# A change to a kernel

A Trainium2 kernel in raw Bass. Each change is traced through the code before it is run; then its result is given, and at the end why.

## The inputs

From the reference program:

~~~python
kernel_name = 'mk_seq_postln_d1_jaxref_r8_20844c'
_drawn_inputs = setup_inputs
def setup_inputs(seed: int=0):
    np.random.seed(seed)
    _w = jnp.asarray
    def _L0_attn_setup():
        import jax, jax.numpy as jnp
        import numpy as np
        HEADS = 16
        SEGS = 8
        def _rotate_half(x):
            x1, x2 = jnp.split(x, 2, axis=-1)
            return jnp.concatenate([-x2, x1], axis=-1)
        def _split_heads(t, h):
            b, n, dim = t.shape
            d = dim // h
            return t.reshape(b, n, h, d).transpose(0, 2, 1, 3).reshape(b * h, n, d)
        def _merge_heads(t, b, h):
            c, n, d = t.shape
            return t.reshape(b, h, n, d).transpose(0, 2, 1, 3).reshape(b, n, h * d)
        key = jax.random.key(seed)
        ks = jax.random.split(key, 5)
        b, n, dim = (2, 512, 128)
        x = jax.random.normal(ks[0], (b, n, dim), dtype=jnp.float32)
        w = lambda k: jax.random.normal(k, (dim, dim), dtype=jnp.float32) * 0.02
        return {'x': x, 'Wq': w(ks[1]), 'Wkv': w(ks[2]), 'Wo': w(ks[3]), 'bo': jnp.zeros((dim,), jnp.float32), 'Wo0': w(ks[4]), 'bo0': jnp.zeros((dim,), jnp.float32)}
    _L0_attn_in = _L0_attn_setup()
    def _L0_ffn_setup():
        import jax, jax.numpy as jnp
        import numpy as np
        B, S, H, F, E = (4, 256, 128, 512, 8)
        key = jax.random.key(seed)
        ks = jax.random.split(key, 8)
        s = 1.0 / np.sqrt(H)
        sf = 1.0 / np.sqrt(F)
        return {'x': jax.random.normal(ks[0], (B, S, H), jnp.float32), 'wr': jax.random.uniform(ks[1], (H, E), jnp.float32, -s, s), 'br': jax.random.uniform(ks[2], (E,), jnp.float32, -s, s), 'w1': jax.random.uniform(ks[3], (E, H, F), jnp.float32, -s, s), 'b1': jax.random.uniform(ks[4], (E, F), jnp.float32, -s, s), 'w2': jax.random.uniform(ks[5], (E, F, H), jnp.float32, -sf, sf), 'b2': jax.random.uniform(ks[6], (E, H), jnp.float32, -sf, sf)}
    _L0_ffn_in = _L0_ffn_setup()
    _d = {'L0_attn_x': _L0_attn_in['x'], 'L0_attn_Wq': _L0_attn_in['Wq'], 'L0_attn_Wkv': _L0_attn_in['Wkv'], 'L0_attn_Wo': _L0_attn_in['Wo'], 'L0_attn_bo': _L0_attn_in['bo'], 'L0_attn_Wo0': _L0_attn_in['Wo0'], 'L0_attn_bo0': _L0_attn_in['bo0'], 'L0_ffn_wr': _L0_ffn_in['wr'], 'L0_ffn_br': _L0_ffn_in['br'], 'L0_ffn_w1': _L0_ffn_in['w1'], 'L0_ffn_b1': _L0_ffn_in['b1'], 'L0_ffn_w2': _L0_ffn_in['w2'], 'L0_ffn_b2': _L0_ffn_in['b2']}
    _x0 = _d['L0_attn_x']
    _d['L0_attn_x'] = jax.random.normal(jax.random.fold_in(jax.random.key(seed), 1), (32, 256, 128), dtype=_x0.dtype)
    del _x0
    return _d
def setup_inputs(seed=0):
    import zlib
    import numpy as np
    out = dict(_drawn_inputs(seed))
    spreads = {'L0_attn_bo': (0.0, 0.1), 'L0_attn_bo0': (0.0, 0.1)}
    factors = {'L0_attn_Wq': 8.0,
     'L0_attn_Wkv': 2.697,
     'L0_attn_Wo': 2.929,
     'L0_attn_Wo0': 5.347,
     'L0_ffn_b1': 3.136}
    for name, (base, spread) in spreads.items():
        noise = np.random.default_rng([zlib.crc32(name.encode()), seed]).standard_normal(out[name].shape)
        drawn = base * np.exp(spread * noise) if base else spread * noise
        out[name] = jnp.asarray(drawn.astype(out[name].dtype))
    for name, factor in factors.items():
        out[name] = (out[name] * factor).astype(out[name].dtype)
    return out
~~~

## The kernel

This version passes the check below. Parts that the changes do not touch are left out, as marked.

~~~python
from contextlib import ExitStack
import numpy as np
import concourse.bass as bass
from concourse import mybir
F32 = mybir.dt.float32
BF16 = mybir.dt.bfloat16
I32 = mybir.dt.int32
ACT = mybir.ActivationFunctionType
ALU = mybir.AluOpType
AX = mybir.AxisListType
P = 128
BATCHES, SEQ, DIM = 32, 256, 128
HEADS, HD = 16, 8
SEG = 32
WIN = 2 * SEG
UNITS = BATCHES * SEQ // P
TOKENS = BATCHES * SEQ
EXPERTS, FF = 8, 512
CH = FF // P
ROW = DIM + 4
# ... lines 21 to 23 left out
MASKED = -1e30
EPS = 1e-5
SCALE = float(HD) ** -0.5
CF = {}
CB = {}
def _layout(table, widths):
    at = 0
    for name, w in widths:
# ... lines 32 to 38 stand in the diff
    f = np.zeros((P, NF), np.float32)
    b = np.zeros((P, NB), np.float32)
    def put(a, table, name, v):
        lo, hi = table[name]
        a[:, lo:hi] = np.broadcast_to(v, (P, hi - lo))
    p = np.arange(P)
    put(f, CF, "ident", np.eye(P))
    inv_freq = (np.float32(1.0) / np.float32(10000.0) ** (np.arange(0, HD, 2, dtype=np.float32) / np.float32(HD)))
    angle = np.arange(SEQ, dtype=np.float32)[:, None] * inv_freq.astype(np.float32)[None, :]
# ... lines 48 to 61 stand in the diff
    put(f, CF, "first", REGION * np.arange(8)[None])
    put(f, CF, "part", p[:, None])
    put(f, CF, "half", -0.5)
    put(f, CF, "upto", 128.0 * np.arange(64)[None])
    e = np.arange(8)
# ... lines 67 to 84 stand in the diff
    return f, b.astype(mybir.dt.np(BF16))
def layer(nc, x, wq, wkv, wo, bo, wo0, bo0, wr, br, w1, b1, w2, b2, cf, cb, out):
    ctx = ExitStack()
    with ctx:
        def sb(name, shape, dt=F32):
            return ctx.enter_context(nc.sbuf_tensor(name, shape, dt))
        def psum(name, shape):
            return ctx.enter_context(nc.psum_tensor(name, shape, F32))
        def sem(name):
            return ctx.enter_context(nc.semaphore(name))
        routed = nc.dram_tensor("routed_rows", [EXPERTS * REGION + P, ROW], F32).ap()
        x_rows = x.rearrange("b (c p) d -> b p c d", p=P)
# ... lines 97 to 103 stand in the diff
        w2_sb = sb("w2_sb", [P, EXPERTS * CH * P])
        bias_in = sb("bias_in", [EXPERTS, FF + P])
        bias_rest = sb("bias_rest", [EXPERTS, 2, FF + P])
        bias_part = sb("bias_part", [EXPERTS, 3, FF + P], BF16)
        bias3 = sb("bias3", [3, EXPERTS, FF + P], BF16)
        def cfs(name, rows=P):
            lo, hi = CF[name]
            return cf_sb[0:rows, lo:hi]
        def cbs(name, rows=P):
            lo, hi = CB[name]
            return cb_sb[0:rows, lo:hi]
        ident, ident_b = cfs("ident"), cbs("ident")
        mask = cbs("mask").rearrange("p (c n) -> p c n", c=2)
        pick = cbs("pick", 96).rearrange("p (c n) -> p c n", c=2)
        x_in = sb("x_in", [P, 2, 2, P])
        x_bias = sb("x_bias", [P, 4, P])
        xT = sb("xT", [P, 2, SEQ])
# ... lines 121 to 129 stand in the diff
        max_part = sb("max_part", [96, 2, P], BF16)
        prob = sb("prob", [P, 2, 1024])
        prob_t = sb("prob_t", [P, 2, 1024])
        tree = sb("tree", [P, 32, 16])
        tree2 = sb("tree2", [P, 32, 8])
        tree3 = sb("tree3", [P, 32, 4])
# ... lines 136 to 143 stand in the diff
        mean_part = sb("mean_part", [P, 2, 1])
        row = sb("row", [P, 4, ROW])
        x1T = sb("x1T", [P, 2, P])
# ... lines 147 to 169 left out
        S = psum("S", [P, 4, 512])
        O = psum("O", [P, 2, 512])
        B6 = psum("B6", [P, 512])
        B7 = psum("B7", [P, 512])
        weights_in, experts_in, biases_in, bias_parts_in = sem("weights_in"), sem("experts_in"), sem("biases_in"), sem("bias_parts_in")
# ... lines 175 to 184 stand in the diff
        shifted, prob_ready, prob_t_ready = sem("shifted"), sem("prob_ready"), sem("prob_t_ready")
        tree_step, key_sum_ready, total_made, inverse_ready, inverse_wide, inverse_copied = (
            sem(n) for n in ("tree_step", "key_sum_ready", "total_made", "inverse_ready", "inverse_wide", "inverse_copied"))
        values_made, headed_ready = sem("values_made"), sem("headed_ready")
        attn_made, resid_ready, stats_ready, mv_ready, veps_ready, inv_ready, rstd_ready = (
            sem(n) for n in ("attn_made", "resid_ready", "stats_ready", "mv_ready", "veps_ready", "inv_ready", "rstd_ready"))
        row_ready, x1T_made, x1T_ready, route_made = sem("row_ready"), sem("x1T_made"), sem("x1T_ready"), sem("route_made")
        score_ready, top_ready, at_top_ready, keyed_ready, ktop_ready, chosen_ready = (
            sem(n) for n in ("score_ready", "top_ready", "at_top_ready", "keyed_ready", "ktop_ready", "chosen_ready"))
        rank_made, place8_ready, place_prod_ready, place_ready, place_i_ready, base_ready = (
            sem(n) for n in ("rank_made", "place8_ready", "place_prod_ready", "place_ready", "place_i_ready", "base_ready"))
# ... lines 196 to 201 left out
        sum2_ready, stats2_ready, mv2_ready, veps2_ready, rstd2_ready, done_ready, token_ready = (
            sem(n) for n in ("sum2_ready", "stats2_ready", "mv2_ready", "veps2_ready", "rstd2_ready", "done_ready", "token_ready"))
        tile_out = [sem(f"tile_out{i}") for i in range(RING)]
        WEIGHTS = 16 * 11
        def held(eng, count):
            return count if isinstance(count, int) else eng.compute_val(count)
# ... lines 208 to 219 stand in the diff
        def tile_loop(eng, slot):
            for t in range(2 * RING):
                slot(t, t // RING, t, t, t % RING)
            with eng.Fori(2, TILES // RING - 1) as r:
# ... lines 224 to 231 left out
        def _(sp):
# ... lines 233 to 242 left out
            sp.dma_start(bo_sb[:, 1], bo.partition_broadcast(P)).then_inc(weights_in, 16)
            sp.dma_start(bo_sb[SEG:P, 0], bo.partition_broadcast(P - SEG)).then_inc(weights_in, 16)
            sp.dma_start(bo_sb[0:SEG, 0], bo0.partition_broadcast(SEG)).then_inc(weights_in, 16)
            sp.dma_start(bias_in[:, 0:FF], b1).then_inc(biases_in, 16)
            sp.dma_start(bias_in[:, FF:], b2).then_inc(biases_in, 16)
# ... lines 248 to 254 stand in the diff
            def load(batch, par):
                sp.wait_ge(x_bias_ready, batch - 1)
# ... lines 257 to 266 stand in the diff
            sp.wait_ge(pads_out, 16 * (EXPERTS + 1))
            def slot(t, r, lo, hi, j):
                if lo >= RING:
                    sp.wait_ge(sum2_ready, t - (RING - 1))
                    sp.wait_ge(token_ready, t - (RING - 1))
                at = sp.value_load(tile_row_i[0:1, bass.ds(t, 1)], min_val=0, max_val=EXPERTS * REGION)
                sp.dma_start(rows_in[:, j], routed[bass.ds(at, P), :]).then_inc(rows_loaded[j], 16)
            tile_loop(sp, slot)
            for i in range(RING):
                sp.wait_ge(tile_out[i], 16 * (TILES // RING))
        @block.tensor
        def _(pe):
            def turn_x(batch, par):
                pe.wait_ge(x_loaded[par], (batch // 2 + 1) * 16 if isinstance(batch, int) else batch * 8 + (8 if par else 16))
# ... lines 281 to 290 stand in the diff
                    mm = pe.transpose(B6[:, pair * P:(pair + 1) * P],
# ... lines 292 to 317 stand in the diff
                c, par = j % 2, j // 2
                nv, nx, nq = b + j // 2 + 1, b + j // 2 + 2, b + (j + 3) // 2
                prep_v = j % 2 == 0 and hi // 2 + 1 < BATCHES
                prep_x = j % 2 == 0 and hi // 2 + 2 < BATCHES
# ... lines 322 to 364 stand in the diff
                    pe.wait_ge(prob_ready, k + 1)
# ... lines 366 to 372 stand in the diff
                if lo >= 4 and j % 2 == 0:
                    rank(b + j // 2 - 2)
                totals(k)
# ... lines 376 to 382 stand in the diff
                for i in range(2):
                    mm = pe.matmul(B7[:, P + 8 * i:P + 8 * i + 8], x1T[:, i], wr_sb[:, :], start=True, stop=True)
                mm.then_inc(route_made, 1)
# ... lines 386 to 394 left out
            def values(k, b, lo, j):
# ... lines 396 to 399 left out
                if lo >= 1:
                    pe.wait_ge(headed_ready, k)
                if j % 2 == 0:
                    pe.wait_ge(v_ready, batches)
# ... lines 404 to 425 stand in the diff
                both = chosen[:, :, :].rearrange("p a e -> p (a e)")
                pe.matmul(B7[:, 0:16], cbs("below"), both, start=True, stop=False, skip_group_check=True)
                pe.matmul(B7[:, 8:16], cbs("ones"), chosen[:, 0], start=False, stop=True, skip_group_check=True)
# ... lines 429 to 465 stand in the diff
            def turn_rows(t, r, tlo, j):
                pe.wait_ge(rows_loaded[j], r * 16 + 16)
# ... lines 468 to 510 left out
            tile_loop(pe, tile_slot)
# ... lines 512 to 541 stand in the diff
                                  AX.X, ALU.max).then_inc(max_ready, 1)
            def max_parts(k, c, m, j):
                dst = max_part[:, c].rearrange("m (s b i) -> m s b i", s=2, b=2)
                def by_segment(a):
                    return a[:, :].rearrange("m (s i) -> m s i", s=2)
# ... lines 547 to 553 stand in the diff
                dve.wait_ge(neg_ready, k + 1)
                dve.tensor_copy(dst[0:32], wide(neg_max)).then_inc(part1_ready, 1)
                if m is not None:
# ... lines 557 to 565 left out
            def invert(u):
                dve.wait_ge(total_made, u + 1)
                dve.reciprocal(inverse[:, :], B7[0:32, P:P + WIN]).then_inc(inverse_ready, 1)
# ... lines 569 to 577 stand in the diff
                return a[:, :].unsqueeze(2).to_broadcast([P, 2, 8])
# ... lines 579 to 588 left out
            def key_experts(m):
                dve.wait_ge(at_top_ready, m + 1)
                dve.tensor_tensor(keyed[:, :, :], at_top[:, :, :], both(cfs("rev")), ALU.mult).then_inc(keyed_ready, 1)
# ... lines 592 to 601 left out
            def deviation_parts(u, c):
                dve.wait_ge(resid_ready, u + 1)
                dve.bn_stats(stats[:, :], resid[:, c]).then_inc(stats_ready, 1)
            def deviation(u, c):
                settled(dve)
                dve.wait_ge(stats_ready, u + 1)
                dve.bn_aggr(mean_var[:, c], stats[:, :]).then_inc(mv_ready, 1)
# ... lines 609 to 631 left out
            def slot(k, b, lo, hi, j):
# ... lines 633 to 636 left out
                prep_x = j % 2 == 0 and hi // 2 + 2 < BATCHES
                prep_q = j % 2 == 1 and (hi + 3) // 2 < BATCHES
                m = b + j // 2 - 2 if lo >= 4 and j % 2 == 0 else None
                placed = b + j // 2 - 2 if lo >= 5 and j % 2 else None
                if placed is not None:
                    positions.sent = 16 * (placed // 2) if isinstance(k, int) else b * 8 - 16
# ... lines 643 to 682 stand in the diff
                for step in (add_score, top_score, find_top, key_experts, top_key, one_hot):
# ... lines 684 to 756 left out
        def _(act):
            def copy_xT(batch, par):
                act.wait_ge(xT_made, batch + 1)
# ... lines 760 to 775 stand in the diff
                               scale=SCALE).then_inc(prob_ready, 1)
            def copy_x1T(m, read):
# ... lines 778 to 784 stand in the diff
                    act.wait_ge(row_out[ring], sent)
# ... lines 786 to 792 stand in the diff
                prep_v = j % 2 == 0 and hi // 2 + 1 < BATCHES
                prep_x = j % 2 == 0 and hi // 2 + 2 < BATCHES
                prep_q = j % 2 == 1 and (hi + 3) // 2 < BATCHES
                if lo >= 4 and j % 2 == 0:
# ... lines 797 to 819 stand in the diff
            copy_x1T(UNITS // 2 - 2, None)
            normalise(UNITS - 1, 1, 3, 16 * ((UNITS - 1) // 4))
            copy_x1T(UNITS // 2 - 1, None)
# ... lines 823 to 838 left out
        def _(pool):
# ... lines 840 to 845 left out
            for i in range(4):
                nc.gpsimd.tensor_copy(row[:, i, DIM:DIM + 1], cfs("tok")[:, i:i + 1]).then_inc(token_set, 1)
# ... lines 848 to 858 stand in the diff
            def add_bias(batch, par, blo):
                pool.wait_ge(x_loaded[par], (batch // 2 + 1) * 16 if isinstance(batch, int) else batch * 8 + (8 if par else 16))
                if blo >= 2:
                    pool.wait_ge(resid_ready, add_bias.used)
                nc.gpsimd.tensor_tensor(x_bias[:, 2 * par:2 * par + 2], x_in[:, par], bo_sb[:, :, :], ALU.add).then_inc(x_bias_ready, 1)
            def sum_keys(u, c):
                src = prob[:, c].rearrange("p (g k) -> p g k", k=SEG)
                steps = [src, tree[:, :, :], tree2[:, :, :], tree3[:, :, :], tree4[:, :, :]]
                pool.wait_ge(prob_ready, u + 1)
                for n in range(4):
                    w = SEG >> (n + 1)
                    nc.gpsimd.tensor_tensor(steps[n + 1], steps[n][:, :, 0:w], steps[n][:, :, w:2 * w], ALU.add).then_inc(tree_step, 1)
                    pool.wait_ge(tree_step, u * 4 + n + 1)
                nc.gpsimd.tensor_tensor(key_sum[:, :].unsqueeze(2), tree4[:, :, 0:1], tree4[:, :, 1:2], ALU.add).then_inc(key_sum_ready, 1)
            def inverse_deviation(u, c):
                units = held(pool, u + 1)
                settled(pool)
                pool.wait_ge(mv_ready, units)
                nc.gpsimd.tensor_scalar(mean_neg[:, c], mean_var[:, c, 0:1], -1.0, 0.0, ALU.mult, ALU.add)
                nc.gpsimd.tensor_scalar(veps[:, :], mean_var[:, c, 1:2], 1.0, EPS, ALU.mult, ALU.add).then_inc(veps_ready, 1)
                pool.wait_ge(veps_ready, units)
                nc.gpsimd.tensor_tensor(rstd[:, c], veps[:, :], cfs("half"), ALU.pow).then_inc(inv_ready, 1)
                pool.wait_ge(inv_ready, units)
                nc.gpsimd.tensor_tensor(mean_part[:, c], mean_neg[:, c], rstd[:, c], ALU.mult).then_inc(rstd_ready, 1)
            def send(u, m, ring, ulo):
# ... lines 884 to 894 left out
                nc.gpsimd.indirect_dma_start(out=routed, out_offset=bass.IndirectOffsetOnAxis(ap=place_i[:, ring:ring + 1], axis=0),
                                             in_=row[:, ring], in_offset=None).then_inc(row_out[ring], 16)
            def slot(k, b, lo, hi, j):
                c = j % 2
                nv, nx, nq = b + j // 2 + 1, b + j // 2 + 2, b + (j + 3) // 2
# ... lines 900 to 928 stand in the diff
            for e in range(EXPERTS):
# ... lines 930 to 937 left out
                nc.gpsimd.tensor_tensor(rstd2[:, j % 2], veps2[:, :], cfs("half"), ALU.pow).then_inc(rstd2_ready, 1)
# ... lines 939 to 971 left out
~~~

## The check

Each version is built for the chip and then run in the instruction-level simulator with its race detector on. The run must end, and the outputs must be finite and agree with the reference within bounds. A version can fail by a data race, a semaphore race, a deadlock, NaN or inf, wrong values, a read of memory that it has not written, or a refusal by the build. The simulator fills memory that was never written with NaN and refuses most reads of bytes that still belong to an earlier tile.

## Change 1, to the kernel above

~~~diff
--- before.py
+++ after.py
@@ -32,7 +32,7 @@
         table[name] = (at, at + w)
         at += w
     return at
-NF = _layout(CF, [("ident", P), ("cos", SEQ), ("sin", SEQ), ("own8", 8), ("pairs", WIN), ("heads", 2 * P), ("tok", 4),
+NF = _layout(CF, [("ident", P), ("cos", SEQ), ("sin", SEQ), ("own2", 2), ("pairs", WIN), ("heads", 2 * P), ("tok", 4),
                   ("rev", 8), ("first", 8), ("part", 1), ("half", 1), ("upto", 64), ("before", 64), ("tile", TILES)])
 NB = _layout(CB, [("ident", P), ("mask", 2 * 512), ("pick", 2 * 512), ("below", P), ("ones", P)])
 def constants():
@@ -48,14 +48,14 @@
     angle = np.concatenate([angle, angle], axis=-1).astype(np.float32)
     d = p % HD
     put(f, CF, "cos", np.cos(angle)[:, d].T)
-    put(f, CF, "sin", (np.sin(angle)[:, d] * np.where(d < HD // 2, -1.0, 1.0)[None, :]).T)
-    put(f, CF, "own8", (p[:, None] // HD % 8 == np.arange(8)[None]))
+    put(f, CF, "sin", (np.sin(angle)[:, d] * np.where(d < HD // 2, 1.0, -1.0)[None, :]).T)
+    put(f, CF, "own2", (p[:, None] // HD % 2 == np.arange(2)[None]))
     c = np.arange(WIN)
     put(f, CF, "pairs", (p[:, None] // 64 == c[None] // 32) & (p[:, None] % 32 == c[None] % 32))
     heads = np.zeros((P, 2, P), np.float32)
     for n in range(32):
-        half, pair, h = n // 16, n // 8 % 2, n % 8
-        heads[n, pair, (half * 8 + h) * HD:(half * 8 + h + 1) * HD] = 1.0
+        pair, h = n // HEADS, n % HEADS
+        heads[n, pair, h * HD:(h + 1) * HD] = 1.0
     put(f, CF, "heads", heads.reshape(P, -1))
     put(f, CF, "tok", p[:, None] + P * np.arange(4)[None])
     put(f, CF, "rev", 8.0 - np.arange(8)[None])
@@ -67,18 +67,17 @@
     put(f, CF, "before", (e[None, :] <= e[:, None]).reshape(1, 64))
     put(f, CF, "tile", np.arange(TILES)[None])
     put(b, CB, "ident", np.eye(P))
-    mask = np.zeros((P, 2, 2, 8, SEG), np.float32)
+    mask = np.zeros((P, 2, HEADS, SEG), np.float32)
     block, query = p // SEG % 2, p % SEG
     key = np.arange(SEG)
     causal = (block[:, None] == 1) & (key[None, :] > query[:, None])
-    mask += np.where(causal, MASKED, 0.0)[:, None, None, None, :]
-    mask[:SEG, 0, 0] = MASKED
+    mask += np.where(causal, MASKED, 0.0)[:, None, None, :]
+    mask[:SEG, 0] = MASKED
     put(b, CB, "mask", mask.reshape(P, -1))
-    pick = np.zeros((4, 32, 2, 2, 8, SEG), np.float32)
-    for half in range(2):
-        for pair in range(2):
-            for h in range(8):
-                pick[:3, half * 16 + pair * 8 + h, half, pair, h] = 1.0
+    pick = np.zeros((4, 32, 2, HEADS, SEG), np.float32)
+    for pair in range(2):
+        for h in range(HEADS):
+            pick[:3, pair * HEADS + h, pair, h] = 1.0
     put(b, CB, "pick", pick.reshape(P, -1))
     put(b, CB, "below", p[:, None] < p[None, :])
     put(b, CB, "ones", 1.0)
@@ -97,7 +96,7 @@
         out_rows = out.rearrange("b n d -> (b n) d")
         cf_sb, cb_sb = sb("cf_sb", [P, NF]), sb("cb_sb", [P, NB], BF16)
         wq_sb, wkv_sb, wo_sb, wo0_sb = (sb(n, [P, P]) for n in ("wq_sb", "wkv_sb", "wo_sb", "wo0_sb"))
-        wq_rot, wkv_rot = sb("wq_rot", [P, P]), sb("wkv_rot", [P, P])
+        wo_own, wo0_own = sb("wo_own", [P, 2, P]), sb("wo0_own", [P, 2, P])
         wr_sb, br_sb = sb("wr_sb", [P, 8]), sb("br_sb", [P, 8])
         bo_sb = sb("bo_sb", [P, 2, P])
         w1_sb = sb("w1_sb", [P, EXPERTS * FF])
@@ -121,9 +120,9 @@
         k_cos, k_sin, q_cos, q_sin = (sb(n, [P, SEQ]) for n in ("k_cos", "k_sin", "q_cos", "q_sin"))
         qT = sb("qT", [P, 2, SEQ])
         kv_win = sb("kv_win", [P, 2, 8, 2, SEG])
-        k_own = sb("k_own", [P, 2, 8, SEQ])
-        V_STEP = 4 * P + HD
-        v_own = sb("v_own", [P, 2, 4 * V_STEP])
+        k_own = sb("k_own", [P, 2, HEADS, SEQ])
+        V_STEP = 4 * P + 2 * HD
+        v_own = sb("v_own", [P, 2, 2 * V_STEP])
         row_max = sb("row_max", [P, 2, 32])
         neg_max, rest1 = sb("neg_max", [32, 64]), sb("rest1", [32, 64])
         part2 = sb("part2", [32, 64], BF16)
@@ -136,8 +135,8 @@
         tree4 = sb("tree4", [P, 32, 2])
         key_sum = sb("key_sum", [P, 32])
         inverse = sb("inverse", [32, 64])
-        inverse_sb = sb("inverse_sb", [P, P])
-        headed = sb("headed", [P, 2, P])
+        inverse_sb = sb("inverse_sb", [P, 2, P])
+        headed = sb("headed", [P, 2, 2, P])
         resid = sb("resid", [P, 2, P])
         stats, mean_var, veps, rstd = sb("stats", [P, 6]), sb("mean_var", [P, 2, 2]), sb("veps", [P, 1]), sb("rstd", [P, 2, 1])
         mean_neg = sb("mean_neg", [P, 2, 1])
@@ -175,10 +174,12 @@
         x_loaded = [sem(f"x_loaded{i}") for i in range(2)]
         setup_dve, setup_pool = sem("setup_dve"), sem("setup_pool")
         xT_made, xT_ready = sem("xT_made"), sem("xT_ready")
-        k_made, k_turned, k_ready, k_own_ready = sem("k_made"), sem("k_turned"), sem("k_ready"), sem("k_own_ready")
+        k_made, k_turned, k_added, k_ready = (sem(n) for n in ("k_made", "k_turned", "k_added", "k_ready"))
+        k_own_ready = [sem(f"k_own_ready{i}") for i in range(2)]
         q_made, q_turned, q_ready = sem("q_made"), sem("q_turned"), sem("q_ready")
         v_made, v_ready = sem("v_made"), sem("v_ready")
         x_bias_ready = sem("x_bias_ready")
+        k_own_zero, rot_made = sem("k_own_zero"), sem("rot_made")
         scores_made, max_ready, max_turned = sem("scores_made"), sem("max_ready"), sem("max_turned")
         neg_ready, part1_ready, part2_ready, max_parts_ready = (
             sem(n) for n in ("neg_ready", "part1_ready", "part2_ready", "max_parts_ready"))
@@ -208,12 +209,12 @@
         def settled(eng):
             eng.wait_ge(setup_pool, 1)
         def unit_loop(eng, slot):
-            for k in range(8):
+            for k in range(12):
                 slot(k, k // 4 * 2, k, k, k % 4)
-            with eng.Fori(2, UNITS // 4 - 1) as r:
+            with eng.Fori(3, UNITS // 4 - 1) as r:
                 k0, b0 = eng.snap(r * 4), eng.snap(r * 2)
                 for j in range(4):
-                    slot(k0 + j, b0, 8, UNITS - 5, j)
+                    slot(k0 + j, b0, 12, UNITS - 5, j)
             for j in range(4):
                 k = UNITS - 4 + j
                 slot(k, UNITS // 2 - 2, k, k, j)
@@ -248,7 +249,7 @@
             sp.dma_start(w1_sb[:, :].rearrange("p (e f) -> p e f", e=EXPERTS), w1.rearrange("e h f -> h e f")).then_inc(experts_in, 16)
             sp.dma_start(w2_sb[:, :].rearrange("p (e c n) -> p e c n", e=EXPERTS, c=CH),
                          w2.rearrange("e (c p) n -> p e c n", p=P)).then_inc(experts_in, 16)
-            sp.wait_ge(setup_dve, 9)
+            sp.wait_ge(setup_dve, 7)
             for part in range(3):
                 sp.dma_start(bias3[part:part + 1].rearrange("a e n -> a (e n)"),
                              bias_part[:, part, :]).then_inc(bias_parts_in, 16)
@@ -257,10 +258,19 @@
                 sp.wait_ge(xT_made, batch - 1)
                 sp.dma_start(x_in[:, par], x_rows[bass.ds(batch, 1)].rearrange("b p c d -> (b p) c d")
                              if not isinstance(batch, int) else x_rows[batch]).then_inc(x_loaded[par], 16)
+            def spread_k(batch, par):
+                sp.wait_ge(k_added, batch + 1)
+                for h in range(HEADS):
+                    rows = slice(HD * h, HD * h + HD)
+                    sp.dma_start(k_own[rows, par, h].rearrange("p (s k) -> p s k", k=SEG), kv_win[rows, par, :, 1]).then_inc(k_own_ready[par], 16)
+            sp.wait_ge(k_own_zero, 1)
+            spread_k(0, 0)
+            spread_k(1, 1)
             with sp.Fori(1, BATCHES // 2) as r:
                 b0 = sp.snap(r * 2)
-                load(b0, 0)
-                load(b0 + 1, 1)
+                for par in range(2):
+                    load(b0 + par, par)
+                    spread_k(b0 + par, par)
             sp.wait_ge(table_ready, 1)
             for i in range(4):
                 sp.wait_ge(row_out[i], 16 * (UNITS // 4))
@@ -281,10 +291,9 @@
                 for c in range(2):
                     mm = pe.transpose(O[:, 0, c * P:(c + 1) * P], x_in[:, par, c], ident)
                 mm.then_inc(xT_made, 1)
-            def project(batch, par, w, w_rot, made):
+            def project(batch, par, w, made):
                 pe.wait_ge(xT_ready, batch + 1)
-                pe.matmul(B6[:, 0:SEQ], w[:, :], xT[:, par], start=True, stop=True)
-                pe.matmul(B6[:, SEQ:], w_rot[:, :], xT[:, par], start=True, stop=True).then_inc(made, 1)
+                pe.matmul(B6[:, 0:SEQ], w[:, :], xT[:, par], start=True, stop=True).then_inc(made, 1)
             def turn_v(batch, par):
                 pe.wait_ge(k_ready, batch + 1)
                 for pair in range(4):
@@ -292,26 +301,23 @@
                                       kv_win[:, par, 2 * pair:2 * pair + 2].rearrange("p s b k -> p (s b k)"), ident)
                 mm.then_inc(v_made, 1)
             def masks(c):
-                for half in range(2):
-                    pe.matmul(S[:, 2 * c + half], ident_b, mask[:, c], start=True, stop=False, skip_group_check=True)
+                for pair in range(2):
+                    pe.matmul(S[:, 2 * c + pair], ident_b, mask[:, min(c + pair, 1)], start=True, stop=False, skip_group_check=True)
             def scores(c, par, pair):
-                for half in range(2):
-                    rows = slice(64 * half, 64 * half + 64)
-                    for s2 in range(2):
-                        for blk in range(2):
-                            s = 4 * c + 2 * pair + s2
-                            if s - 1 + blk < 0:
-                                continue
-                            quad = 32 * (2 * s2 + blk)
-                            mm = pe.matmul(S[quad:quad + 32, 2 * c + half, 256 * pair:256 * pair + 256],
-                                           qT[rows, par, SEG * s:SEG * s + SEG],
-                                           k_own[rows, par, :, SEG * (s - 1 + blk):SEG * (s + blk)],
-                                           start=False, stop=False, skip_group_check=True)
+                for s2 in range(2):
+                    for blk in range(2):
+                        s = 4 * c + 2 * pair + s2
+                        if s - 1 + blk < 0:
+                            continue
+                        quad = 32 * (2 * s2 + blk)
+                        mm = pe.matmul(S[quad:quad + 32, 2 * c + pair], qT[:, par, SEG * s:SEG * s + SEG],
+                                       k_own[:, par, :, SEG * (s - 1 + blk):SEG * (s + blk)],
+                                       start=False, stop=False, skip_group_check=True)
                 if pair == 1:
                     mm.then_inc(scores_made, 1)
             def shift(c, ring):
-                for half in range(2):
-                    mm = pe.matmul(S[:, 2 * c + half], max_part[:, ring], pick[:, half], start=False, stop=True,
+                for pair in range(2):
+                    mm = pe.matmul(S[:, 2 * c + pair], max_part[:, ring], pick[:, pair], start=False, stop=True,
                                    skip_group_check=True)
                 mm.then_inc(shifted, 1)
             def slot(k, b, lo, hi, j):
@@ -322,43 +328,42 @@
                 prep_q = j % 2 == 1 and (hi + 3) // 2 < BATCHES
                 pe.wait_ge(max_ready, k + 1)
                 if lo >= 1:
-                    if j % 2 == 0 and (hi + 2) // 2 < BATCHES:
-                        pe.wait_ge(q_turned, nv + 1)
-                    elif j % 2 and (hi + 3) // 2 < BATCHES:
-                        pe.wait_ge(k_turned, nq + 1)
-                    elif j % 2 and (hi + 1) // 2 < BATCHES:
-                        pe.wait_ge(v_ready, nq)
+                    pe.wait_ge(inverse_ready, k)
+                if lo >= 5 and j % 2:
+                    pe.wait_ge(base_ready, b + (j - 1) // 2 - 1)
                 if lo >= 4 and j % 2 == 0:
                     turn_rows_of_pair(b + j // 2 - 2, j)
-                pe.transpose(B6[0:32, 0:P], row_max[:, c], ident).then_inc(max_turned, 1)
+                pe.transpose(B7[0:32, 0:P], row_max[:, c], ident).then_inc(max_turned, 1)
                 if hi + 1 < UNITS:
                     if j % 2 == 1:
-                        batches = held(pe, b + (j + 1) // 2 + 1)
+                        batches, spread = held(pe, b + (j + 1) // 2 + 1), held(pe, b * (8 * HEADS) + ((j + 1) // 4 + 1) * (16 * HEADS))
                         settled(pe)
                         pe.wait_ge(q_ready, batches)
-                        pe.wait_ge(k_own_ready, batches)
+                        pe.wait_ge(k_own_ready[(j + 1) // 2 % 2], spread)
                     scores((c + 1) % 2, (j + 1) // 2 % 2, 0)
                 if lo >= 1:
-                    if lo >= 5 and j % 2:
-                        pe.wait_ge(base_ready, b + (j - 1) // 2 - 1)
+                    pe.wait_ge(neg_ready, k + 1)
+                    if lo >= 4 and j % 2 == 0:
+                        pe.wait_ge(x1T_ready, b + j // 2 - 1)
                     spread_inverse(k - 1)
-                if hi + 1 < UNITS:
-                    scores((c + 1) % 2, (j + 1) // 2 % 2, 1)
                 if lo >= 4 and j % 2 == 0:
                     pe.wait_ge(inverse_copied, k)
                     route(b + j // 2 - 2)
                 pe.wait_ge(max_parts_ready, k + 1)
                 shift(c, c)
-                if prep_v and lo >= 4:
-                    pe.wait_ge(x1T_ready, b + j // 2 - 1)
+                if hi + 1 < UNITS:
+                    scores((c + 1) % 2, (j + 1) // 2 % 2, 1)
                 if prep_v:
+                    if lo >= 1:
+                        pe.wait_ge(q_turned, nv + 1)
                     turn_v(nv, (j // 2 + 1) % 2)
                 if prep_x:
                     if lo >= 1:
                         pe.wait_ge(headed_ready, k)
                     turn_x(nx, j // 2 % 2)
                 if prep_q:
-                    project(nq, (j + 3) // 2 % 2, wq_sb, wq_rot, q_made)
+                    pe.wait_ge(k_turned, nq + 1)
+                    project(nq, (j + 3) // 2 % 2, wq_sb, q_made)
                 if lo >= 1:
                     output(k - 1, (c + 1) % 2, b + j // 2 - 1 if lo >= 4 and j % 2 == 0 else None)
                 if hi + 2 < UNITS:
@@ -366,7 +371,7 @@
                     masks(c)
                 if prep_x:
                     pe.wait_ge(v_ready, nv + 1)
-                    project(nx, j // 2 % 2, wkv_sb, wkv_rot, k_made)
+                    project(nx, j // 2 % 2, wkv_sb, k_made)
                 values(k, b, lo, j)
                 if lo >= 1:
                     pe.wait_ge(resid_ready, k)
@@ -376,7 +381,7 @@
             def turn_rows_of_pair(m, ring):
                 pe.wait_ge(row_ready, 2 * m + 2)
                 for i in range(2):
-                    mm = pe.transpose(B6[:, P * (i + 1):P * (i + 2)], row[:, ring + i, 0:P], ident)
+                    mm = pe.transpose(B7[:, P * (i + 1):P * (i + 2)], row[:, ring + i, 0:P], ident)
                 mm.then_inc(x1T_made, 1)
             def route(m):
                 pe.wait_ge(x1T_ready, m + 1)
@@ -404,22 +409,24 @@
                 for s2 in range(2):
                     rows = slice(64 * s2, 64 * s2 + 64)
                     for pair in range(2):
-                        for h in range(4):
+                        for a in range(2):
                             for g in range(4):
-                                v_at = V_STEP * h - HD * h + P * (2 * c + pair) + 32 * g
-                                p_at = 512 * (g // 2) + 256 * pair + 128 * (g % 2) + 32 * h
-                                mm = pe.matmul(O[32 * g:32 * g + 32, s2, 32 * pair:32 * pair + 32],
-                                               v_own[rows, par, v_at:v_at + 32], prob_t[rows, c, p_at:p_at + 32],
-                                               start=(h == 0), stop=(h == 3))
+                                v_at = (V_STEP - 2 * HD) * a + P * (2 * c + pair) + 32 * g
+                                p_at = 512 * pair + 128 * g + 64 * a
+                                mm = pe.matmul(O[32 * g:32 * g + 32, s2, 0:P].rearrange("p (h r i) -> p h r i", h=2, r=2)[:, :, pair],
+                                               v_own[rows, par, v_at:v_at + 32], prob_t[rows, c, p_at:p_at + 64],
+                                               start=(a == 0), stop=(a == 1))
                 mm.then_inc(values_made, 1)
             def output(u, c, scored):
                 pe.wait_ge(headed_ready, u + 1)
                 pe.wait_ge(inverse_copied, u + 1)
                 if scored is not None:
                     pe.wait_ge(score_ready, scored)
-                mm = pe.matmul(B7[:, 0:P], headed[:, c], wo_sb[:, :], start=True, stop=True)
+                for h in range(2):
+                    mm = pe.matmul(B7[:, 0:P], headed[:, c, h], wo_own[:, h], start=(h == 0), stop=(h == 1))
                 if c == 0:
-                    mm = pe.matmul(B7[0:SEG, 0:P], headed[:, c, 0:SEG], wo0_sb[:, :], start=True, stop=True)
+                    for h in range(2):
+                        mm = pe.matmul(B7[0:SEG, 0:P], headed[:, c, h, 0:SEG], wo0_own[:, h], start=(h == 0), stop=(h == 1))
                 mm.then_inc(attn_made, 1)
             def rank(m):
                 pe.wait_ge(chosen_ready, m + 1)
@@ -429,37 +436,38 @@
                 pe.matmul(B7[:, 16:24], cbs("ones"), chosen[:, 0], start=True, stop=False, skip_group_check=True)
                 pe.matmul(B7[:, 16:24], cbs("ones"), chosen[:, 1], start=False, stop=True, skip_group_check=True).then_inc(rank_made, 1)
             pe.wait_ge(weights_in, WEIGHTS)
-            pe.wait_ge(setup_dve, 3)
+            pe.wait_ge(setup_dve, 1)
             turn_x(0, 0)
-            project(0, 0, wkv_sb, wkv_rot, k_made)
+            project(0, 0, wkv_sb, k_made)
             turn_x(1, 1)
             pe.wait_ge(k_turned, 1)
-            project(0, 0, wq_sb, wq_rot, q_made)
+            project(0, 0, wq_sb, q_made)
             masks(0)
             masks(1)
             pe.wait_ge(q_turned, 1)
             turn_v(0, 0)
             pe.wait_ge(v_ready, 1)
-            project(1, 1, wkv_sb, wkv_rot, k_made)
-            pe.wait_ge(k_own_ready, 1)
+            project(1, 1, wkv_sb, k_made)
+            pe.wait_ge(k_own_ready[0], 16 * HEADS)
             pe.wait_ge(q_ready, 1)
             scores(0, 0, 0)
             scores(0, 0, 1)
             pe.wait_ge(k_turned, 2)
-            project(1, 1, wq_sb, wq_rot, q_made)
+            project(1, 1, wq_sb, q_made)
             pe.wait_ge(q_turned, 2)
             unit_loop(pe, slot)
             last = UNITS - 1
+            pe.wait_ge(inverse_ready, UNITS)
             pe.wait_ge(base_ready, UNITS // 2 - 2)
             spread_inverse(last)
             pe.wait_ge(inverse_copied, UNITS)
             output(last, 1, None)
             for m in (UNITS // 2 - 2, UNITS // 2 - 1):
-                turn_rows_of_pair(m, m % 2 * 2)
                 if m == UNITS // 2 - 2:
                     pe.wait_ge(resid_ready, UNITS)
                 else:
                     pe.wait_ge(base_ready, m)
+                turn_rows_of_pair(m, m % 2 * 2)
                 route(m)
                 rank(m)
             ones3 = cbs("ones", 3)
@@ -512,30 +520,33 @@
             second_product(TILES - 1, TILES - 1, RING - 1)
         @block.vector
         def _(dve):
+            dve.memset(k_own[:, :, :, :].rearrange("p a h n -> p (a h n)"), 0.0).then_inc(k_own_zero, 1)
             dve.wait_ge(weights_in, WEIGHTS)
-            for w, w_rot in ((wq_sb, wq_rot), (wkv_sb, wkv_rot)):
-                src = w[:, :].rearrange("p (h t d) -> p h t d", h=HEADS, t=2)
-                dst = w_rot[:, :].rearrange("p (h t d) -> p h t d", h=HEADS, t=2)
-                dve.tensor_copy(dst[:, :, 0], src[:, :, 1])
-                dve.tensor_copy(dst[:, :, 1], src[:, :, 0]).then_inc(setup_dve, 1)
+            for h in range(2):
+                dve.tensor_scalar(wo_own[:, h], wo_sb[:, :], cfs("own2")[:, h:h + 1], None, ALU.mult)
+                dve.tensor_scalar(wo0_own[:, h], wo0_sb[:, :], cfs("own2")[:, h:h + 1], None, ALU.mult)
             dve.tensor_copy(base[:, 1], cfs("first")).then_inc(setup_dve, 1)
             dve.memset(max_part[:, :, :], 0.0).then_inc(setup_dve, 1)
             dve.wait_ge(biases_in, 32)
             dve.tensor_copy(bias_part[:, 0], bias_in[:, :]).then_inc(setup_dve, 1)
+            dve.wait_ge(setup_dve, 3)
+            dve.tensor_tensor(bias_rest[:, 0], bias_in[:, :], bias_part[:, 0], ALU.subtract).then_inc(setup_dve, 1)
+            dve.wait_ge(setup_dve, 4)
+            dve.tensor_copy(bias_part[:, 1], bias_rest[:, 0]).then_inc(setup_dve, 1)
             dve.wait_ge(setup_dve, 5)
-            dve.tensor_tensor(bias_rest[:, 0], bias_in[:, :], bias_part[:, 0], ALU.subtract).then_inc(setup_dve, 1)
+            dve.tensor_tensor(bias_rest[:, 1], bias_rest[:, 0], bias_part[:, 1], ALU.subtract).then_inc(setup_dve, 1)
             dve.wait_ge(setup_dve, 6)
-            dve.tensor_copy(bias_part[:, 1], bias_rest[:, 0]).then_inc(setup_dve, 1)
-            dve.wait_ge(setup_dve, 7)
-            dve.tensor_tensor(bias_rest[:, 1], bias_rest[:, 0], bias_part[:, 1], ALU.subtract).then_inc(setup_dve, 1)
-            dve.wait_ge(setup_dve, 8)
             dve.tensor_copy(bias_part[:, 2], bias_rest[:, 1]).then_inc(setup_dve, 1)
-            def turn(batch, made, turned, free, by_cos, by_sin, blo):
+            def turn(batch, made, turned, free, by_cos, by_sin, blo, turns):
                 dve.wait_ge(made, batch + 1)
                 if blo >= 1:
                     dve.wait_ge(free, batch)
+                dve.tensor_tensor(by_sin[:, :], B6[:, 0:SEQ], cfs("sin"), ALU.mult).then_inc(rot_made, 1)
                 dve.tensor_tensor(by_cos[:, :], B6[:, 0:SEQ], cfs("cos"), ALU.mult)
-                dve.tensor_tensor(by_sin[:, :], B6[:, SEQ:], cfs("sin"), ALU.mult).then_inc(turned, 1)
+                turns = held(dve, turns)
+                settled(dve)
+                dve.wait_ge(rot_made, turns)
+                dve.stream_shuffle(by_sin[:, :], by_sin[:, :], [i ^ (HD // 2) for i in range(32)]).then_inc(turned, 1)
             def row_maximum(u, c):
                 dve.wait_ge(scores_made, u + 1)
                 dve.tensor_reduce(row_max[:, c], S[:, 2 * c:2 * c + 2].rearrange("p a (g k) -> p (a g) k", k=SEG),
@@ -547,7 +558,7 @@
                 def wide(a):
                     return by_segment(a).unsqueeze(2).to_broadcast([32, 2, 2, SEG])
                 dve.wait_ge(max_turned, k + 1)
-                dve.tensor_reduce(by_segment(neg_max), B6[0:32, 0:P].rearrange("m (s b i) -> m s i b", s=2, b=2),
+                dve.tensor_reduce(by_segment(neg_max), B7[0:32, 0:P].rearrange("m (s b i) -> m s i b", s=2, b=2),
                                   AX.X, ALU.max, negate=True).then_inc(neg_ready, 1)
                 if m is not None:
                     pick_places(m)
@@ -569,9 +580,10 @@
             def divide(u, c):
                 dve.wait_ge(inverse_copied, u + 1)
                 dve.wait_ge(values_made, u + 1)
-                dve.tensor_tensor(headed[:, c].rearrange("p (r s i) -> p s r i", r=2, s=2),
-                                  O[:, :, 0:WIN].rearrange("p s (r i) -> p s r i", r=2),
-                                  inverse_sb[:, :].rearrange("p (r s i) -> p s r i", r=2, s=2), ALU.mult).then_inc(headed_ready, 1)
+                dve.tensor_tensor(headed[:, c].rearrange("p h (r s i) -> p s (h r) i", r=2, s=2),
+                                  O[:, :, 0:P].rearrange("p s (q i) -> p s q i", i=SEG),
+                                  inverse_sb[:, :, :].rearrange("p h (r s i) -> p s (h r) i", r=2, s=2),
+                                  ALU.mult).then_inc(headed_ready, 1)
             def both(a):
                 return a.unsqueeze(1).to_broadcast([P, 2, 8])
             def all8(a):
@@ -643,40 +655,37 @@
                 max_parts(k, c, placed, j)
                 if lo >= 1:
                     divide(k - 1, o)
+                if lo >= 1 and j % 2 == 0 and (hi + 2) // 2 < BATCHES:
+                    turn(nv, q_made, q_turned, q_ready, q_cos, q_sin, 2, k + 4)
+                if prep_q:
+                    turn(nq, k_made, k_turned, k_ready, k_cos, k_sin, 2, k + 4)
                 if m is not None:
                     add_score(m)
-                if hi + 1 < UNITS:
-                    row_maximum(k + 1, o)
-                if m is not None:
                     top_score(m)
                 turn_probs(k, c)
                 if m is not None:
                     find_top(m)
+                if hi + 1 < UNITS:
+                    row_maximum(k + 1, o)
+                if m is not None:
+                    key_experts(m)
                 if lo >= 1:
                     add_residual.batch = b + (j - 1) // 2
                     add_residual(k - 1, o, (j - 1) % 4)
                 if m is not None:
-                    key_experts(m)
-                if lo >= 1:
-                    deviation_parts(k - 1, o)
-                if m is not None:
                     top_key(m)
-                if lo >= 1:
-                    deviation(k - 1, o)
-                if m is not None:
                     one_hot(m)
-                if prep_x:
-                    turn(nx, k_made, k_turned, k_ready, k_cos, k_sin, 2)
-                if prep_q:
-                    turn(nq, q_made, q_turned, q_ready, q_cos, q_sin, 2)
                 invert(k)
                 if m is not None:
                     add_places(m, j // 2)
-            turn(0, k_made, k_turned, k_ready, k_cos, k_sin, 0)
-            turn(0, q_made, q_turned, q_ready, q_cos, q_sin, 0)
-            turn(1, k_made, k_turned, k_ready, k_cos, k_sin, 1)
+                if lo >= 1:
+                    deviation_parts(k - 1, o)
+                    deviation(k - 1, o)
+            turn(0, k_made, k_turned, k_ready, k_cos, k_sin, 0, 1)
+            turn(0, q_made, q_turned, q_ready, q_cos, q_sin, 0, 2)
+            turn(1, k_made, k_turned, k_ready, k_cos, k_sin, 1, 3)
             row_maximum(0, 0)
-            turn(1, q_made, q_turned, q_ready, q_cos, q_sin, 1)
+            turn(1, q_made, q_turned, q_ready, q_cos, q_sin, 1, 4)
             unit_loop(dve, slot)
             last = UNITS - 1
             def choose_and_place(m):
@@ -760,16 +769,9 @@
                 act.copy(xT[:, par], O[:, 0, 0:SEQ]).then_inc(xT_ready, 1)
             def copy_v(batch, par):
                 act.wait_ge(v_made, batch + 1)
-                act.copy(v_own[:, par].rearrange("p (h x) -> p h x", h=4)[:, :, 0:4 * P]
-                         .rearrange("p h (q r) -> p h q r", r=32)[:, :, :, 0:HD],
-                         B6[:, :].rearrange("p (q h d) -> p h q d", h=4, d=HD)).then_inc(v_ready, 1)
-            def spread_k(batch, par, heads):
-                act.wait_ge(k_ready, batch + 1)
-                for h in heads:
-                    ins = act.activation(k_own[:, par, h].rearrange("p (s k) -> p s k", s=8), kv_win[:, par, :, 1],
-                                         ACT.Copy, scale=cfs("own8")[:, h:h + 1])
-                if heads[-1] == 7:
-                    ins.then_inc(k_own_ready, 1)
+                act.copy(v_own[:, par].rearrange("p (a x) -> p a x", a=2)[:, :, 0:4 * P]
+                         .rearrange("p a (q r) -> p a q r", r=32)[:, :, :, 0:2 * HD],
+                         B6[:, :].rearrange("p (q a d) -> p a q d", a=2, d=2 * HD)).then_inc(v_ready, 1)
             def exponentials(u, c):
                 act.wait_ge(shifted, u + 1)
                 act.activation(prob[:, c], S[:, 2 * c:2 * c + 2].rearrange("p a n -> p (a n)"), ACT.Exp,
@@ -778,7 +780,7 @@
                 act.wait_ge(x1T_made, m + 1)
                 if read is not None:
                     act.wait_ge(neg_ready, read)
-                act.copy(x1T[:, :].rearrange("p a n -> p (a n)"), B6[:, P:3 * P]).then_inc(x1T_ready, 1)
+                act.copy(x1T[:, :].rearrange("p a n -> p (a n)"), B7[:, P:3 * P]).then_inc(x1T_ready, 1)
             def normalise(u, c, ring, sent):
                 act.wait_ge(rstd_ready, u + 1)
                 if sent is not None:
@@ -786,7 +788,7 @@
                 act.activation(row[:, ring, 0:P], resid[:, c], ACT.Identity, bias=mean_part[:, c], scale=rstd[:, c]).then_inc(row_ready, 1)
             def copy_inverse(u):
                 act.wait_ge(inverse_wide, u + 1)
-                act.copy(inverse_sb[:, :], B7[:, 0:P]).then_inc(inverse_copied, 1)
+                act.copy(inverse_sb[:, :, :], B7[:, 0:P].unsqueeze(1).to_broadcast([P, 2, P])).then_inc(inverse_copied, 1)
             def slot(k, b, lo, hi, j):
                 c = j % 2
                 nv, nx, nq = b + j // 2 + 1, b + j // 2 + 2, b + (j + 3) // 2
@@ -797,23 +799,17 @@
                     copy_x1T(b + j // 2 - 2, k + 1)
                 if lo >= 1:
                     copy_inverse(k - 1)
-                if lo >= 2:
-                    normalise(k - 2, c, (j + 2) % 4, None if lo < 6 else 16 * ((k - 2) // 4) if isinstance(k, int)
-                              else b * 8 + (-16 if j < 2 else 0))
-                if prep_q:
-                    spread_k(nq, (j + 3) // 2 % 2, range(5))
                 exponentials(k, c)
                 if prep_v:
                     copy_v(nv, (j // 2 + 1) % 2)
                 if prep_x:
                     copy_xT(nx, j // 2 % 2)
-                if prep_q:
-                    spread_k(nq, (j + 3) // 2 % 2, range(5, 8))
+                if lo >= 2:
+                    normalise(k - 2, c, (j + 2) % 4, None if lo < 6 else 16 * ((k - 2) // 4) if isinstance(k, int)
+                              else b * 8 + (-16 if j < 2 else 0))
             copy_xT(0, 0)
             copy_xT(1, 1)
             copy_v(0, 0)
-            spread_k(0, 0, range(8))
-            spread_k(1, 1, range(8))
             unit_loop(act, slot)
             copy_inverse(UNITS - 1)
             normalise(UNITS - 2, 0, 2, 16 * ((UNITS - 2) // 4))
@@ -848,11 +844,13 @@
             nc.gpsimd.tensor_scalar(pad[:, DIM:DIM + 1], cfs("part"), 1.0, float(TOKENS), ALU.mult, ALU.add).then_inc(setup_pool, 1)
             pool.wait_ge(setup_pool, 5)
             pool.dma_start(routed[EXPERTS * REGION:EXPERTS * REGION + P, :], pad[:, :]).then_inc(pads_out, 16)
-            def add_k(batch, par):
+            def add_k(batch, par, previous):
+                cos, sin = (a[:, :].rearrange("p (s k) -> p s k", k=SEG) for a in (k_cos, k_sin))
                 pool.wait_ge(k_turned, batch + 1)
-                by_seg = [a[:, :].rearrange("p (s k) -> p s k", k=SEG) for a in (k_cos, k_sin)]
-                nc.gpsimd.tensor_tensor(kv_win[:, par, :, 1], by_seg[0], by_seg[1], ALU.add)
-                nc.gpsimd.tensor_tensor(kv_win[:, par, 1:, 0], by_seg[0][:, 0:7], by_seg[1][:, 0:7], ALU.add).then_inc(k_ready, 1)
+                if previous:
+                    nc.gpsimd.tensor_tensor(kv_win[:, par, 1:, 0], cos[:, 0:7], sin[:, 0:7], ALU.add).then_inc(k_ready, 1)
+                else:
+                    nc.gpsimd.tensor_tensor(kv_win[:, par, :, 1], cos, sin, ALU.add).then_inc(k_added, 1)
             def add_q(batch, par):
                 pool.wait_ge(q_turned, batch + 1)
                 nc.gpsimd.tensor_tensor(qT[:, par], q_cos[:, :], q_sin[:, :], ALU.add).then_inc(q_ready, 1)
@@ -900,29 +898,32 @@
                 prep_v = j % 2 == 0 and hi // 2 + 1 < BATCHES
                 prep_x = j % 2 == 0 and hi // 2 + 2 < BATCHES
                 prep_q = j % 2 == 1 and (hi + 3) // 2 < BATCHES
+                if lo >= 2:
+                    inverse_deviation(k - 2, c)
+                if lo >= 1 and prep_v:
+                    add_k(nv, (j // 2 + 1) % 2, True)
+                if lo >= 5:
+                    send.sent = (16 * ((k - 5) // 4) if isinstance(k, int) else b * 8 - (32 if j < 1 else 16))
+                    send(k - 5, b + (j - 5) // 2, (j - 5) % 4, k - 5 if isinstance(k, int) else 4)
+                if lo >= 1 and prep_v:
+                    add_q(nv, (j // 2 + 1) % 2)
+                if prep_q:
+                    add_k(nq, (j + 3) // 2 % 2, False)
+                sum_keys(k, c)
                 if j % 2 and hi + 1 < UNITS:
                     add_bias.used = k - 1
                     add_bias(b + (j + 1) // 2, (j + 1) // 2 % 2, (lo + 1) // 2)
-                if lo >= 5 and j % 2:
-                    for i in range(2):
-                        send.sent = 16 * ((k - 5 + i) // 4) if isinstance(k, int) else b * 8 - 16
-                        send(k - 5 + i, b + j // 2 - 2, j - 1 + i, k - 5 + i if isinstance(k, int) else 4)
-                sum_keys(k, c)
-                if lo >= 1:
-                    inverse_deviation(k - 1, (c + 1) % 2)
-                if prep_x:
-                    add_k(nx, j // 2 % 2)
-                if prep_q:
-                    add_q(nq, (j + 3) // 2 % 2)
-            add_k(0, 0)
-            add_q(0, 0)
-            add_bias(0, 0, 0)
-            add_k(1, 1)
-            add_q(1, 1)
+            for batch in range(2):
+                add_k(batch, batch, False)
+                add_k(batch, batch, True)
+                add_q(batch, batch)
+                if batch == 0:
+                    add_bias(0, 0, 0)
             unit_loop(pool, slot)
             last = UNITS - 1
+            inverse_deviation(last - 1, 0)
             inverse_deviation(last, 1)
-            for u in range(last - 3, UNITS):
+            for u in range(last - 4, UNITS):
                 send.sent = 16 * (u // 4)
                 send(u, u // 2, u % 4, u)
             pool.wait_ge(pad_at_ready, 1)
~~~

### Trace

1. Diff in order.
 - Constants: `own8` becomes `own2`, the `sin` sign flips, and `heads`, `mask` and `pick` are re-indexed to (pair, head).
 - SBUF: `wo_own`/`wo0_own` replace `wq_rot`/`wkv_rot`. `k_own` becomes [P,2,16,256], `v_own` 2×1056, and `inverse_sb` and `headed` gain a parity axis.
 - Semaphores: `k_added`, `k_own_ready[2]`, `k_own_zero` and `rot_made` are new.
 - `unit_loop` peels 12 slots.
 - SP: waits for `setup_dve` 7; `spread_k` becomes 16 DMAs per batch.
 - PE: one projection matmul, K=128 scores, max transposes and x1T moved from B6 to B7, new waits, new `values` and `output`.
 - DVE: memset, setup, `turn` with `stream_shuffle`, new slot order.
 - ACT: `spread_k` removed, `normalise` later.
 - Pool: `add_k` split, deviation of k-2, one `send` per slot.

2. Rotation. `by_sin` takes raw[d]·sin'[d], then partitions swap by i^4. Row d gets raw[d^4]·sin'[d^4]. For d<4, d^4≥4 has sign -1, the old sign for d<4; the two angles are equal because `angle` is concatenated. `rot_made` counts 4 turns in setup. Slot 1 is the fifth (k+4=5), slot 2 the sixth, slot 3 the seventh; slot 0 has none because of `lo >= 1`. Slot 60 makes the 64th, again k+4. The in-place shuffle waits on that count.

3. Scores. `k_own[:, par, :, ...]` gives 16·32=512 columns, one bank `2*c+pair`. Row 8h..8h+7 of slice h holds K and everything else is the memset's zero, so K=128 contracts to one head. `mask[:, min(c + pair, 1)]` picks the no-previous mask only for c=0, pair=0, and there only rows 0:32. `pick[:, pair]` has row n=pair·16+h, the order of `row_max` over (a g). All three agree.

4. Values. a=1: v_at starts at 512, so a block's 16 data columns at 528+32q land at output offset 16 of the 32; the top is 512+384+96+32=1024, below 1056. p_at=512·pair+128g+64a selects heads 4g+2a and +1. The output AP is [32,2,32]=64 columns. Rows of a wrong head parity are finite cross products; `wo_own` masks them with `own2` and the two matmuls accumulate. The start on pair 1 clears bits after pair 0's sum is complete. `divide` merges (h r) at strides 128 and 64, four steps of 64. The `v_own` padding is zeroed in lines not printed, if there.

5. Does the inverse layout still match? `heads[n, pair, 8h..]` spreads row pair·16+h, and `key_sum` has that order. The copy repeats it over h by broadcast, and `inverse_sb` is read in the same order.

6. Setup counts. DVE increments: base 1, memset 2, part0 3, rest0 4, part1 5, rest1 6, part2 7. The waits 3, 4, 5, 6 and SP's 7 fit. PE's wait of 1 follows the four `wo_own` operations in the DVE queue. `weights_in` covers their inputs: 11 transfers.

7. `spread_k` count. Each batch gives 16·16=256 on its parity semaphore. j=1: b·128+256 for batch b+1; j=3: b·128+512 for batch b+2. Both are full totals. The Trainium skill's DMA page warns that two DMAs in flight on one semaphore can satisfy a partial count. Here only the whole sum is waited for, and the next batch of that parity cannot start: `k_added` needs `k_turned`, then `k_made`, and PE projects it only after waiting for the former total.

8. Overwriting. K of b+2 is projected at j=0 after both `scores` of unit k+1, the last reader of `k_own[:,0]`. `kv_win[...,1]` is rewritten in pool slot j=1, past `turn_v(b)` and the DMAs that read it. `k_cos`/`k_sin` are read twice; the next turn waits for `k_ready`, raised by the second read. The memset precedes the DMAs by `sp.wait_ge(k_own_zero, 1)`.

9. B6. `turn_v` waits `q_turned`, the K projection waits `v_ready, nv + 1`, the Q projection waits `k_turned, nq + 1`. `turned` is on the shuffle, after both B6 reads in the strict FIFO.

10. B7, the crowded bank, even slot k≥4. PE enters with `inverse_ready` k and `resid_ready` k met, then writes the x1T rows and max transpose. DVE reads at `max_turned`; ACT waits `neg_ready` k+1 before x1T. PE waits `neg_ready` and `x1T_ready` before `spread_inverse`, `inverse_copied` before `route`, `score_ready` before `output`, `resid_ready` before `rank`. `totals` follows; DVE's `invert` precedes `add_places`, so the rank read comes after it. The odd slot waits `base_ready` m+1 before transposing. If `base_ready` came from `pick_places`, which follows `max_turned`, that would be a cycle; its producer is not printed, while `rank`'s results and `add_places` in the even slot fit it.

11. Deadlock. SP: `load(3)` sits behind `spread_k(2)`, needing pool slot 1, while PE needs `load(3)` at slot 2. `load(4)` needs `add_bias(2)` in pool slot 3, and PE needs it at slot 4. DVE in an even slot turns Q before `add_score`; its `q_made` came from the previous odd slot, while `route` precedes PE's `q_turned` wait. `row_maximum` follows `turn_probs`, whose shift precedes the second `scores`. Setup: `scores(0,0)` needs DMAs 0, DVE turns K1 before `row_maximum(0)`, so no ring.

12. Deviation and send. `normalise(k-2)` at slot k needs pool's `inverse_deviation(k-2)`, first in pool slot k, fed by DVE slot k-1. Does pool overwrite `rstd[:,c]` under `normalise(k-4)`? `mv_ready` k-1 comes after `turn_probs(k-1)`, whose exponential follows that normalise in ACT's FIFO. `send(k-5)`: j=0 gives (4K-5)//4=K-2, 8b-32; j≥1 gives 8b-16; m at j=0 is b-3. Peeling 12 keeps u≥7 in the loop. Unit 58 leaves in slot 63; the tail starts at 59. `normalise(63)` needs `send(59)`, which follows both tail deviations; `mv_ready` 64 comes from DVE's unprinted tail. PE's tail takes row_ready 62 for m=30, then `base_ready` 31.

13. Space. `k_own` adds 16 KiB, `v_own` gives back 8 KiB, the rest adds about 2.5 KiB; printed tensors stay well under the limit. `nv` in DVE's slot is assigned in unprinted lines.

14. Weighing. No fault followed from a printed line. The riskiest new access is PE's max transpose into B7; `pe.wait_ge(inverse_ready, k)`, `base_ready` and `resid_ready` close it before, `neg_ready` after. Residual risk is in the unprinted `base_ready` producer and DVE tail. The forecast is a pass.

Verdict before the run: it passes the check (chance of passing: 85 in 100).

### Result

The version passed the check.

## Why change 1 passed

A near version failed with a data race:

~~~text
RaceCondition: Single-core race (core 0)
READ(bias_part) without proper synchronization with prior op WRITE(bias_part) which is DVE instruction #10, but this READ is only synchronized with DVE instructions through #9.
Prior Instruction I-5127 : DVE TensorCopy wait:S[setup_dve]>=4 out=[dt.bfloat16@bias_part_set+640:[[1920, 8], [1, 640]]] in=[dt.float32@bias_rest_set:[[1280, 8], [1, 640]]]  update:S[setup_dve]++1
Current Instruction I-5129 : DVE TensorTensor wait:S[setup_dve]>=3 out=[dt.float32@bias_rest_set+640:[[1280, 8], [1, 640]]] in=[dt.float32@bias_rest_set:[[1280, 8], [1, 640]], dt.bfloat16@bias_part_set+640:[[1920, 8], [1, 640]]] op=AluOpType.subtract  update:S[setup_dve]++1
~~~

From that version to this one (the hunks that bear on the fault; 6 others are left out):

~~~diff
--- before.py
+++ after.py
@@ -533,7 +534,7 @@
             dve.wait_ge(setup_dve, 4)
             dve.tensor_copy(bias_part[:, 1], bias_rest[:, 0]).then_inc(setup_dve, 1)
-            dve.wait_ge(setup_dve, 3)
+            dve.wait_ge(setup_dve, 5)
             dve.tensor_tensor(bias_rest[:, 1], bias_rest[:, 0], bias_part[:, 1], ALU.subtract).then_inc(setup_dve, 1)
-            dve.wait_ge(setup_dve, 4)
+            dve.wait_ge(setup_dve, 6)
             dve.tensor_copy(bias_part[:, 2], bias_rest[:, 1]).then_inc(setup_dve, 1)
             def turn(batch, made, turned, free, by_cos, by_sin, blo, turns):
~~~

The near version broke in the bias split on DVE. `setup_dve` counts base 1, `max_part` memset 2, part0 3, rest0 4, part1 5, rest1 6, part2 7. Removing the two rotation increments moves every target down by two: now 3, 4, 5, 6, and 7 for SP.

The near version had 3 and 4 on the last two waits, targets already met. The message names DVE instruction #10, the copy into `bias_part[:, 1]`, which raises the count to 5, and the subtract that reads it behind `wait:S[setup_dve]>=3`. `dve.wait_ge(setup_dve, 5)` restores the order, and `dve.wait_ge(setup_dve, 6)` does the same for the read of `bias_rest[:, 1]` (the stale 4 there was not reported; likely the same race).

The deciding rule comes from both sources: the message asks for synchronisation with instruction #10, and the Trainium skill's Vector engine page says that queue order and DRAIN do not make a same-engine read-after-write safe. In the kernel before the change, `dve.wait_ge(setup_dve, 7)` and `8` protected these lines, with part1 as increment 7. What the near version would do on a chip was not run.

The trace in hindsight. The forecast was right. Step 6 decided it: it recounts seven increments and matches the waits 3, 4, 5, 6 and SP's 7. One statement is false. Step 10: "PE enters with `inverse_ready` k and `resid_ready` k met"; on entering slot k only `resid_ready` k-1 is met, from the wait in slot k-1, which covers `output(k-2)`. That is enough, because `output(k-1)` has not yet been written. Steps 4, 10, 12 and 13 left points to unprinted lines: the `v_own` padding, the producer of `base_ready`, DVE's tail and `nv`. The pass settles these for the simulator.

To carry over. When a change removes increments from a counting semaphore, recount every later target on it, including waits between dependent Vector instructions on the same queue: a target lowered to one that the same queue has already waited for is already met and orders nothing new.
